# A change to a kernel

A Trainium2 kernel in raw Bass. Each change is traced through the code before it is run; then its result is given, and at the end why.

## The inputs

The reference program's inputs, by name, type and shape:

~~~text
x: float32 [32, 64, 1024]
cond_128: float32 [32, 128]
fside_S_0: float32 [64]
L0_cond_W0: float32 [128, 128]
L0_cond_b0: float32 [128]
L0_cond_W1: float32 [128, 128]
L0_cond_b1: float32 [128]
L0_cond_W2: float32 [128, 8]
L0_cond_b2: float32 [8]
L0_cond_weight: float32 [8, 64, 64, 1]
L0_cond_bias_k: float32 [8, 64]
L0_ffn_gate_w: float32 [1024, 8]
L0_ffn_expert_w: float32 [8, 1024, 1024]
L1_cond_weight: float32 [64, 16, 9]
L1_cond_c_weight: float32 [64, 128]
L1_ffn_weight: float32 [1024, 1024]
L1_ffn_lora_A: float32 [8, 1024, 16]
L1_ffn_lora_B: float32 [8, 16, 1024]
L1_ffn_gw1: float32 [32, 1024]
L1_ffn_gb1: float32 [32]
L1_ffn_ln_gamma: float32 [32]
L1_ffn_ln_beta: float32 [32]
L1_ffn_gw2: float32 [8, 32]
L1_ffn_gb2: float32 [8]
~~~

## The kernel

This version passes the check below. Parts that the changes do not touch are left out, as marked.

~~~python
from contextlib import ExitStack
import numpy as np
import concourse.bass as bass
from concourse import mybir
ALU = mybir.AluOpType
ACT = mybir.ActivationFunctionType
AX = mybir.AxisListType
F32 = mybir.dt.float32
F32R = mybir.dt.float32r
I32 = mybir.dt.int32
U32 = mybir.dt.uint32
P = 128
B, CH, H = 32, 64, 1024
N = B * CH
NT = N // P
E = 8
K8 = 8
SLOTS = 2 * NT + E - 1
HC = H // P
HALF = H // 2
R = 16
HG = 4 * E
TAPS, PAD = 9, 4
PH = 8
CP = P // PH
CQ = CH // CP
WINS = (TAPS - 1 + PH - 1) // PH + 1
MW = (H + 2 * PAD) // PH
# ... lines 29 to 40 stand in the diff
CREDIT, DMA_CREDIT = 1, 16
G1W = E * R + HG
def columns(widths):
    at, out = 0, {}
    for name, w in widths:
        out[name] = (at, at + w)
        at += w
    return out, at
CA, CA_W = columns([("emb", B), ("w0", P), ("w1", P), ("w2", K8), ("b0", 1), ("b1", 1), ("b2", K8), ("ident", P),
                    ("gate", HC * E), ("kbias", K8), ("half", 2), ("tri", P), ("ones", P), ("iota", P),
                    ("thr", NT - 1), ("cw", CH), ("fside", CH), ("tok", NT), ("pick", E)])
CB, CB_W = columns([("gb1", HG), ("gamma", HG), ("beta", HG), ("gb2", E), ("gw2", E * HG)])
class Chain:
    def __init__(self, eng, sem, base=0):
        self.eng, self.sem, self.base, self.n = eng, sem, base, 0
    def add(self, ins):
        ins.then_inc(self.sem, 1)
        self.n += 1
        return self.n
    def wait(self, n=None):
        self.eng.wait_ge(self.sem, self.base + (self.n if n is None else n))
    def link(self, ins):
        self.add(ins)
        self.wait()
ROW_OF = np.arange(P).reshape(2 * CQ, CP).T.reshape(-1)
def build(nc, x, x_t, kern, x_ph, consts_a, consts_b, expert_w, conv_w, down_w, lora_b, out):
    ctx = ExitStack()
    with ctx:
        def sb(name, shape, dt=F32):
            return ctx.enter_context(nc.sbuf_tensor(name, shape, dt))
        def sem(name):
            return ctx.enter_context(nc.semaphore(name))
        def dram(name, shape, dt=F32):
            return nc.dram_tensor(name, shape, dt, kind="Internal").ap()
        c0_d = dram("c0_scratch", [N, H])
        ctx_d = dram("ctx_scratch", [B, CH])
        y_d = dram("y_scratch", [(SLOTS + 1) * P, H])
        bank = [ctx.enter_context(nc.psum_tensor(f"bank{i}", [P, 512], F32)) for i in range(8)]
        ca = sb("ca", [P, CA_W])
        cb = sb("cb", [P, CB_W])
        conv_sb = sb("conv_sb", [P, WINS, CQ, P])
        down_sb = sb("down_sb", [P, HC, G1W])
        def c(name, rows=P):
            a, b = CA[name]
            return ca[0:rows, a:b]
# ... lines 86 to 88 left out
        with nc.sbuf_tensor("weights_1", [P, 2, HC, H], F32R) as weights_1:
            pass
        res = sb("res", [P, NT, H])
        weights = [sb("weights_0", [P, 2, HC, H], F32R), weights_1]
        w_hi = [w[:, 0] for w in weights]
        w_lo = [w[:, 1] for w in weights]
        with nc.sbuf_tensor("l_hi", [P, HC, P], F32R) as l_hi:
# ... lines 96 to 101 stand in the diff
        x_sb = [res[:, t, :] for t in range(NT)]
        xt_pair = [row(2 * p, 2).rearrange("p (j k m) -> p k j m", j=2, k=HC) for p in range(2)]
        c0_sb = [row(4), row(5)]
        kern_sb = row(4, 2).rearrange("p (o i) -> p o i", o=QO)
        oh_lo = row(7)[:, 0:4 * P].rearrange("p (m n) -> p m n", m=4)
        oh_hi = row(7)[:, 4 * P:8 * P].rearrange("p (m n) -> p m n", m=4)
        raw = [row(i) for i in range(4)]
        yo = row(5)
# ... lines 110 to 122 stand in the diff
        cmp = early[:, 2 * P:2 * P + E * (NT - 1)].rearrange("p (e t) -> p e t", e=E)
        aggb_t = early[:, 4 * P:4 * P + 2 * NT * K8].rearrange("p (t k) -> p t k", k=K8)
        aggb_q = early[:, 7 * P:7 * P + 2 * NT].rearrange("p (t q) -> p t q", q=2)
# ... lines 126 to 131 stand in the diff
        at_m = sb("at_m", [B, 1])
        at_n = sb("at_n", [B, 1])
        at_e = sb("at_e", [B, K8])
# ... lines 135 to 140 stand in the diff
        gsum = sb("gsum", [P, E])
        aggb = sb("aggb", [P, NT])
# ... lines 143 to 152 stand in the diff
        hi_i = sb("hi_i", [P, 4], I32)
        lo_f = sb("lo_f", [P, 4])
        hi_f = sb("hi_f", [P, 4])
        idx_all = sb("idx_all", [P, P], I32)
# ... lines 157 to 186 left out
        ixf2 = sb("ixf2", [P, 2])
        mx2_all = row(5)[:, 2 * NT:4 * NT].rearrange("p (t k) -> p t k", k=2)
        oh_all = row(5)[:, 4 * P:4 * P + 2 * NT * E].rearrange("p (t k e) -> p t k e", t=NT, k=2)
        acc2 = sb("acc2", [P, 2 * E])
# ... lines 191 to 198 stand in the diff
        s_kern = sem("s_kern")
        s_x = [sem(f"s_x_{t}") for t in range(NT)]
        s_raw0 = [sem(f"s_raw0_{j}") for j in range(2)]
        s_gred = sem("s_gred")
# ... lines 203 to 229 left out
        s_cst = [sem(f"s_cst_{j}") for j in range(2)]
# ... lines 231 to 252 left out
        s_y0 = sem("s_y0")
        s_y1 = sem("s_y1")
# ... lines 255 to 259 left out
        s_chC = sem("s_chC")
# ... lines 261 to 269 left out
        s_lora = sem("s_lora")
        s_cv = sem("s_cv")
        s_c1 = sem("s_c1")
        s_ch = sem("s_ch")
# ... lines 274 to 278 left out
        s_m0 = sem("s_m0")
        s_m1 = sem("s_m1")
        s_me0 = sem("s_me0")
        s_me1 = sem("s_me1")
        s_a2 = sem("s_a2")
        s_t2 = sem("s_t2")
# ... lines 285 to 288 left out
        s_twt = sem("s_twt")
        s_th = sem("s_th")
        s_tl = sem("s_tl")
        s_uh = sem("s_uh")
# ... lines 293 to 299 stand in the diff
            with eng.Fori(0, pairs) as pair:
                for odd in range(2):
                    e = pair * 2 + odd
                    first = eng.value_load(cum[0:1, bass.ds(e, 1)], min_val=0, max_val=SLOTS - 1)
                    end = eng.value_load(cum[0:1, bass.ds(e + 1, 1)], min_val=1, max_val=SLOTS)
                    second = eng.snap(first + 1)
                    body(first, e, odd, True)
                    with eng.Fori(second, end) as g:
                        body(g, e, odd, False)
        def turned(it):
            return it - sum(n < it for n in LOADED)
        def block(g, b):
            rows = slice(b * CH, (b + 1) * CH)
# ... lines 313 to 324 stand in the diff
            mlp = CA["ident"][1]
            sp.dma_start(ca[:, 0:mlp], consts_a[:, 0:mlp]).then_inc(s_mlp, 16)
            def load_x(t):
                sp.dma_start(x_sb[t], x[tile_rows(t), :]).then_inc(s_x[t], 16)
            def load_raw0(k):
                sp.dma_start(raw0[k % 2], expert_w[0, k, :, :]).then_inc(s_raw0[k % 2], 16)
# ... lines 331 to 339 left out
            for it in range(NT // 2):
                if it + 2 in LOADED:
                    sp.wait_ge(s_g, (it + 1) * QUAD)
                    n = LOADED.index(it + 2)
                    sp.dma_start(row(it % 2 * 2, 2), x_t[tile_rows(n), :]).then_inc(s_xtl[it % 2], 16)
                for j in range(2):
                    sp.wait_ge(s_cev[j], 2 * (it + 1))
                    sp.dma_start(c0_d[tile_rows(it * 2 + j), :], c0_sb[j]).then_inc(s_cst[j], 16)
                if 1 <= it < HC - 1:
                    sp.wait_ge(s_lo, it)
                    load_raw0(it + 1)
            def load_raw(e, half):
                for k in range(HC // 2):
                    sp.dma_start(raw[k], expert_w[e, half * (HC // 2) + k, :, :].rearrange("o p n -> p (o n)")).then_inc(s_raw[k], 16)
# ... lines 354 to 357 left out
            for j in range(2):
                sp.wait_ge(s_cst[j], 16 * (NT // 2) + DMA_CREDIT)
            sp.wait_ge(s_cum, 1)
            def late_loads():
                sp.wait_ge(s_mlp, 16)
                sp.wait_ge(s_const, 16)
                with sp.Fori(sp.snap(sp.value_load(cum[0:1, E - 1:E], min_val=E - 1, max_val=SLOTS - 1) + 1), SLOTS + 1) as g:
                    sp.dma_start(y_d[bass.ds(sp.snap(g * P), P), :], ca[:, 0:H]).then_inc(s_rest, 16)
                sp.dma_start(cb[:, :], consts_b).then_inc(s_late, 16)
                sp.dma_start(conv_sb[:, :, :, :], conv_w).then_inc(s_late, 16)
                sp.dma_start(down_sb[:, :, :], down_w).then_inc(s_late, 16)
# ... lines 369 to 374 left out
                for j in range(2):
                    sp.dma_start(x_first[j], x_ph[tile_rows(j), :]).then_inc(s_xf[j], 16)
            def expert(e, last, between=None):
                nxt = bass.ds(sp.snap(e * 1 + 1), 1)
                nxt2 = None if last else bass.ds(sp.snap(e * 1 + 2), 1)
                sp.wait_ge(s_lo, (e + 1) * HC + HC // 2)
# ... lines 381 to 383 left out
                if not last:
                    sp.wait_ge(s_lo, (e + 1) * HC + HC)
# ... lines 386 to 392 left out
            def load_res(t, at, j):
                sp.dma_start(res[:, bass.ds(at, 1), :].rearrange("p o n -> p (o n)"), x_ph[bass.ds(t, P), :]).then_inc(s_xr[j], 16)
            def spread_phases(rows, j):
                for q in range(PH):
                    a = q // (PH // 2)
                    sp.dma_start(x1p[j][q * CP:(q + 1) * CP, :, :, a:a + MW - 1].rearrange("c b u w -> c (b u) w"),
                                  rows[:, q * P:(q + 1) * P]).then_inc(s_rel[j], 16)
            def rearrange(at, j, x1, free):
                wait_apart(sp, s_x1, x1)
                wait_apart(sp, s_cv, free)
                spread_phases(res[:, bass.ds(at, 1), :].rearrange("p o n -> p (o n)"), j)
# ... lines 404 to 410 left out
            with sp.Fori(1, NT // 2 - 1) as i:
                at = [sp.snap(i * 2 + j) for j in range(2)]
                counts = [[sp.snap(i * 2 + j - 1), sp.snap((i * 2 + j - 1) * 2)] for j in range(2)]
                ahead = [(sp.snap((i * 2 + j + 2) * P), sp.snap(i * 2 + j + 2)) for j in range(2)]
                for j in range(2):
                    sp.wait_ge(s_xr[j], i * 16)
                    load_res(ahead[j][0], ahead[j][1], j)
                    rearrange(at[j], j, *counts[j])
            for t in range(NT - 2, NT):
# ... lines 420 to 432 stand in the diff
            pool.memset(bd[:, :, :], 0.0).then_inc(s_init, 1)
            pool.memset(pre[:, 0, :], 0.0).then_inc(s_init, 1)
            pool.memset(acc2[:, :], 0.0).then_inc(s_init, 1)
            pool.memset(cumf[:, 0:1], 0.0).then_inc(s_init, 1)
            pool.wait_ge(s_ids, 1)
            for j in range(2):
                pool.wait_ge(s_cst[j], 16 * (NT // 2) + DMA_CREDIT)
            def gather():
                pool.indirect_dma_start(xg, None, c0_d, bass.IndirectOffsetOnAxis(ap=idx[:, 0:1], axis=0)).then_inc(s_xg, 16)
# ... lines 442 to 444 left out
            pool.wait_ge(s_lo, HC)
            for j in range(2):
                pool.memset(x1p[j][0:P // 2, :, :, MW - 1:MW], 0.0).then_inc(s_pad, 1)
                pool.wait_ge(s_pad, 2 * j + 1)
                pool.memset(x1p[j][P // 2:P, :, :, 0:1], 0.0).then_inc(s_pad, 1)
# ... lines 450 to 452 left out
            def fetch_slots(e, start):
                first = pool.value_load(cum[0:1, bass.ds(e, 1)], min_val=0, max_val=SLOTS)
                count = pool.value_load(cnt[0:1, bass.ds(e, 1)], min_val=1, max_val=NT)
                with pool.Fori(start, count) as t:
                    g = first + t
                    pool.tensor_copy(idx[:, :], idx_all[:, bass.ds(pool.snap(e * NT + t), 1)]).then_inc(s_idx, 1)
                    wait_apart(pool, s_idx, g + 1)
                    wait_apart(pool, s_tb, g + CREDIT)
# ... lines 461 to 466 left out
            pool.indirect_dma_start(dump, None, c0_d.rearrange("n (a b) -> (n a) b", b=16),
                                    bass.IndirectOffsetOnAxis(ap=idx[:, 0:1], axis=0)).then_inc(s_xg, 16)
            pool.wait_ge(s_pall, 1)
            pool.wait_ge(s_lo, (E + 1) * HC)
            def take_places(t, j):
                pool.tensor_copy(pos_c[j][:, :], pos_all[:, bass.ds(t * 2, 2)]).then_inc(s_pc, 1)
                wait_apart(pool, s_pc, t + 1)
            def fetch(j):
                for k in range(2):
                    pool.indirect_dma_start(yg[j][:, k, :], None, y_d,
                                            bass.IndirectOffsetOnAxis(ap=pos_c[j][:, k:k + 1], axis=0)).then_inc(s_yg[j][k], 16)
# ... lines 478 to 480 left out
            wait_apart(pool, s_y0, (begun + 1) * 16 + DMA_CREDIT)
            wait_apart(pool, s_y1, (begun + 1) * 16 + DMA_CREDIT)
            fetch(0)
            second = pool.value_load(near[0:1, 0:1], min_val=E, max_val=SLOTS)
            wait_apart(pool, s_y0, second * 16 + DMA_CREDIT)
            wait_apart(pool, s_y1, second * 16 + DMA_CREDIT)
# ... lines 487 to 491 left out
            wait_apart(pool, s_y0, total * 16 + DMA_CREDIT)
            wait_apart(pool, s_y1, total * 16 + DMA_CREDIT)
# ... lines 494 to 501 left out
        def _(act):
# ... lines 503 to 512 left out
            def take_turned(it, n):
# ... lines 514 to 519 left out
                act.activation(xt_pair[it % 2][:, 4 * h:4 * h + 4, j, :],
                               bank[4][:, :].rearrange("p (k m) -> p k m", k=4), ACT.Copy).then_inc(s_xt, 1)
            def take_c0(it, j):
                act.wait_ge(s_c[j], it + 1)
                act.wait_ge(s_cst[j], it * 16 + DMA_CREDIT)
# ... lines 525 to 528 left out
            def round0(k):
                act.wait_ge(s_raw0[k % 2], (k // 2 + 1) * 16)
                act.activation(w_hi[0][:, k, :], raw0[k % 2], ACT.Copy).then_inc(s_hi, 1)
# ... lines 532 to 534 left out
            for g in range(QUAD // 2, QUAD):
                for b in range(2):
                    act.activation(*block(g, b), ACT.Copy).then_inc(s_bda, 1)
# ... lines 538 to 540 left out
            for it in range(NT // 2):
                last = it == NT // 2 - 1
# ... lines 543 to 550 left out
            def round_a(g):
                act.wait_ge(s_ta, g + 1)
                act.wait_ge(s_fa, g)
                act.activation(l_hi[:, 0:4, :], bank[2][:, :].rearrange("p (c m) -> p c m", c=4), ACT.Copy).then_inc(s_ha, 1)
            def round_b(g):
                act.wait_ge(s_tb, g + 1 + CREDIT)
                act.wait_ge(s_h1, g)
                act.activation(l_hi[:, 4:8, :], bank[3][:, :].rearrange("p (c m) -> p c m", c=4), ACT.Copy).then_inc(s_hb, 1)
            def round_w(e, odd, half):
                for k in range(HC // 2):
                    act.wait_ge(s_raw[k], e * 32 + (half + 1) * 16)
                    act.activation(w_hi[1 - odd][:, half * (HC // 2) + k, :], raw[k], ACT.Copy).then_inc(s_hi, 1)
# ... lines 563 to 567 left out
            def slot(g, e, odd, first):
                rows = bass.ds(act.snap(g * P), P)
# ... lines 570 to 572 left out
                act.wait_ge(s_y0, g * 16 + DMA_CREDIT)
                act.activation(yo[:, 0:HALF], bank[0][:, :], ACT.Copy).then_inc(s_e0, 1)
                act.wait_ge(s_e0, g + 1 + CREDIT)
                act.dma_start(y_d[rows, 0:HALF], yo[:, 0:HALF]).then_inc(s_y0, 16)
                round_a(g + 1)
                round_b(g + 1)
                act.wait_ge(s_y1, g * 16 + DMA_CREDIT)
                act.activation(yo[:, HALF:H], bank[1][:, :], ACT.Copy).then_inc(s_e1, 1)
                act.wait_ge(s_e1, g + 1 + CREDIT)
                act.dma_start(y_d[rows, HALF:H], yo[:, HALF:H]).then_inc(s_y1, 16)
# ... lines 583 to 585 left out
            act.wait_ge(s_x1f, 2)
            for j in range(2):
                act.activation(res[:, j, :], x_first[j], ACT.Copy).then_inc(s_home, 1)
            def round_c(t):
# ... lines 590 to 613 stand in the diff
            dve.wait_ge(s_mlp, 16)
            dve.wait_ge(s_pe0, 3)
            ch.link(dve.tensor_tensor(at_l[:, :], bank[7][0:B, 0:K8], c("b2", B), ALU.add))
            ch.link(dve.tensor_reduce(at_m[:, :], at_l[:, :], AX.X, ALU.max))
            dve.tensor_scalar(at_n[:, :], at_m[:, :], -1.0, None, ALU.mult).then_inc(s_sm, 1)
            dve.wait_ge(s_const, 16)
            dve.tensor_reduce(gl[:, :], c("gate").rearrange("p (c e) -> p e c", e=E), AX.X, ALU.add).then_inc(s_gred, 1)
# ... lines 621 to 638 left out
            ch.link(dve.tensor_tensor(aggb_q, aggb_q, c("half").unsqueeze(1).to_broadcast([P, NT, 2]), ALU.mult))
# ... lines 640 to 675 left out
            def route(ch, it):
# ... lines 677 to 695 left out
                dve.tensor_tensor(pre[:, it * 2 + 2, :], pre[:, it * 2 + 1, :], msk[:, 1, :], ALU.add).then_inc(s_m, 1)
# ... lines 697 to 699 left out
            def rest0(k):
                dve.wait_ge(s_hi, k + 1)
                dve.tensor_tensor(w_lo[0][:, k, :], raw0[k % 2], w_hi[0][:, k, :].bitcast(F32), ALU.subtract).then_inc(s_lo, 1)
# ... lines 703 to 733 left out
            def rest_a(g):
                dve.wait_ge(s_ha, g + 1)
                dve.tensor_tensor(l_lo[:, 0:4, :], bank[2][:, :].rearrange("p (c m) -> p c m", c=4),
                                  l_hi[:, 0:4, :].bitcast(F32), ALU.subtract).then_inc(s_la, 1)
            def rest_b(g):
                dve.wait_ge(s_hb, g + 1)
                dve.tensor_tensor(l_lo[:, 4:8, :], bank[3][:, :].rearrange("p (c m) -> p c m", c=4),
                                  l_hi[:, 4:8, :].bitcast(F32), ALU.subtract).then_inc(s_lb, 1)
            rest_a(0)
            rest_b(0)
            dve.tensor_tensor(wd[:, :], mx_all[:, :, 1], mx_all[:, :, 0], ALU.subtract).then_inc(s_wd, 1)
# ... lines 745 to 756 left out
            def rest_w(e, odd, half):
                for k in range(HC // 2):
                    at = half * (HC // 2) + k
                    dve.wait_ge(s_hi, e * HC + (HC + at + 1))
# ... lines 761 to 769 left out
            dve.wait_ge(s_lo, HC)
# ... lines 771 to 783 left out
            with dve.Fori(second, end) as g:
                rest_a(g)
                rest_b(g)
            ch = Chain(dve, s_x1h)
# ... lines 788 to 795 left out
            LC = 15
            def combine(ch, t, j, it):
                rows = res[:, bass.ds(t, 1), :].rearrange("p o n -> p (o n)")
                dve.wait_ge(s_xr[j], it * 16)
                dve.wait_ge(s_yg[j][0], (it + 1) * 16)
                w2 = w_all[:, bass.ds(t, 1), :].rearrange("p o k -> p (o k)")
                ch.link(dve.scalar_tensor_tensor(rows, yg[j][:, 0, :], w2[:, 0:1], rows,
                                                 ALU.mult, ALU.add))
# ... lines 804 to 821 stand in the diff
                down = down_all[:, bass.ds(t, 1), :].rearrange("p o n -> p (o n)")
                dve.tensor_copy(down, bank[2][:, 0:E * R])
                dve.tensor_tensor(hb[:, :], bank[2][:, E * R:G1W], d("gb1"), ALU.add).then_inc(s_g1e, 1)
                wait_apart(dve, s_g1e, t + 1 + CREDIT)
                ch.add(dve.bn_stats(st[:, :], hb[:, :]))
                wait_apart(dve, s_chC, ch.base + ch.n)
                ch.link(dve.bn_aggr(mv[:, :], st[:, :]))
                dve.tensor_scalar(ve[:, :], mv[:, 1:2], LN_EPS, None, ALU.add).then_inc(s_ve, 1)
                dve.wait_ge(s_sd, t + 1)
                ch.link(dve.reciprocal(rs[:, :], sd[:, :]))
                ch.link(dve.tensor_scalar(hn[:, :], hb[:, :], mv[:, 0:1], rs[:, 0:1], ALU.subtract, ALU.mult))
                ch.link(dve.tensor_tensor(hb[:, :], hn[:, :], d("gamma"), ALU.mult))
                ch.link(dve.tensor_tensor(hn[:, :], hb[:, :], d("beta"), ALU.add))
                ch.link(dve.scalar_tensor_tensor(hp[:, :, :], hn[:, :].unsqueeze(1).to_broadcast([P, E, HG]), 0.0,
                                                 d("gw2").rearrange("p (e h) -> p e h", e=E), ALU.max, ALU.mult))
                ch.link(dve.tensor_reduce(gl[:, :], hp[:, :, :], AX.X, ALU.add))
                ch.add(dve.tensor_tensor(gt[:, :], gl[:, :], d("gb2"), ALU.add))
                wait_apart(dve, s_chC, ch.base + ch.n)
                ch.link(dve.max(mx2[:, :], gt[:, :]))
                ch.add(dve.tensor_copy(mx2_all[:, bass.ds(t, 1), :].rearrange("p o k -> p (o k)"), mx2[:, 0:2]))
                ch.link(dve.max_index(ix2[:, :], mx2[:, :], gt[:, :]))
                ch.link(dve.tensor_copy(ixf2[:, :], ix2[:, 0:2]))
                ohv = oh_all[:, bass.ds(t, 1), :, :].rearrange("p o k e -> p (o k) e")
                ch.link(dve.tensor_tensor(ohv, c("iota")[:, 0:E].unsqueeze(1).to_broadcast([P, 2, E]),
                                          ixf2[:, :].unsqueeze(2).to_broadcast([P, 2, E]), ALU.is_equal))
# ... lines 847 to 878 stand in the diff
            ch.link(dve.tensor_scalar(ws[:, :], we[:, :], 1.0, None, ALU.add))
            ch.link(dve.reciprocal(g2[:, :, 0], ws[:, :]))
            ch.link(dve.tensor_tensor(g2[:, :, 1], we[:, :], g2[:, :, 0], ALU.mult))
            dve.wait_ge(s_t2, 1)
# ... lines 883 to 889 left out
            for q in range(TQ):
                rows = down_all[:, q * TG:(q + 1) * TG, :].rearrange("p t (e r) -> p (t e) r", r=R)
                w = w2_all[:, q * TG:(q + 1) * TG, :].rearrange("p t e -> p (t e)").unsqueeze(2).to_broadcast([P, TG * E, R])
                dve.scalar_tensor_tensor(rows, rows, ALPHA, w, ALU.mult, ALU.mult).then_inc(s_tw, 1)
            for h in range(2):
# ... lines 895 to 916 stand in the diff
            ident = c("ident")
            gatec = c("gate").rearrange("p (c e) -> p c e", c=HC)
            pe.wait_ge(s_mlp, 16)
# ... lines 920 to 924 left out
            def turn_x(it, n):
# ... lines 926 to 932 left out
                for k in range(4):
                    at = (4 * h + k) * P
                    mm = pe.transpose(bank[4][:, k * P:(k + 1) * P], x_sb[t][:, at:at + P], ident)
                mm.then_inc(s_t, 1)
            def gate_products(it):
# ... lines 938 to 943 left out
                for k in range(HC):
                    at = k % QUAD * QP
                    mm = pe.matmul(bank[6][at:at + E, 0:2 * P], gatec[:, k, :], xt_pair[it % 2][:, k],
                                   start=(k < QUAD), stop=(k >= HC - QUAD))
                    if k >= HC - QUAD:
                        mm.then_inc(s_g, 1)
            def turn_gate(it):
# ... lines 951 to 953 left out
                for j in range(2):
                    mm = pe.matmul(bank[5][:, G_AT + j * E:G_AT + (j + 1) * E], gt_sb[:, j * P:(j + 1) * P], c("pick"),
                                   start=True, stop=True)
                mm.then_inc(s_gg, 1)
            def mix(it, j, h):
# ... lines 959 to 963 left out
                mm = pe.matmul(bank[2 * j + h][:, :], bd[:, t, :], x_sb[t][:, h * HALF:(h + 1) * HALF], start=True, stop=True)
                if h == 1:
                    mm.then_inc(s_c[j], 1)
            def logits(it):
                pe.wait_ge(s_gev, it + 1)
                for j in range(2):
                    mm = pe.matmul(bank[5][:, L_AT + j * E:L_AT + (j + 1) * E], bd[:, it * 2 + j, :], g_sb[:, j * E:(j + 1) * E],
                                   start=True, stop=True)
                mm.then_inc(s_l, 1)
# ... lines 973 to 977 left out
            def lists(it, first, last):
                pe.wait_ge(s_hot, it + 1)
                for m in range(4):
                    mm = pe.matmul(bank[7][:, 0:P], oh_lo[:, m, :], oh_hi[:, m, :], start=(first and m == 0), stop=(last and m == 3))
                mm.then_inc(s_list, 1)
# ... lines 983 to 1000 left out
            for o in range(QO):
                for g in range(QUAD):
                    rows = slice(g * QP, g * QP + K8)
                    mm = pe.matmul(bank[g][:, o * B:(o + 1) * B],
                                   kern_sb[rows, o, :],
                                   att_t[rows, :], start=True, stop=True)
            mm.then_inc(s_pe0, 1)
# ... lines 1008 to 1010 left out
            for it in range(NT // 2):
                last = it == NT // 2 - 1
# ... lines 1013 to 1023 left out
                if not last:
                    turn_x(it + 1, 2)
                mix(it, 1, 1)
                if not last:
# ... lines 1028 to 1030 left out
                if not last:
# ... lines 1032 to 1035 left out
            pe.matmul(bank[4][:, 0:E], ones, pre[:, NT, :], start=True, stop=True).then_inc(s_cnt, 1)
            for j in range(2):
                pe.wait_ge(s_cev[j], NT)
            def transposes(g):
                pe.wait_ge(s_xg, (g + 1) * 16)
                for half, (bk, s) in enumerate(((2, s_ta), (3, s_tb))):
                    for k in range(4):
                        at = half * 4 + k
                        mm = pe.transpose(bank[bk][:, k * P:(k + 1) * P], xg[:, at * P:(at + 1) * P], ident)
# ... lines 1045 to 1054 stand in the diff
                    pe.wait_ge(s_lo, (e + 1) * HC)
                pe.wait_ge(s_e0, g + CREDIT)
                pe.wait_ge(s_la, g + 1)
                for k in range(HC):
                    if k == 4:
                        pe.wait_ge(s_lb, g + 1)
                    mm = product(k, bank[0], w_hi[odd], w_lo[odd], 0)
                mm.then_inc(s_h0, 1)
                transposes(g + 1)
                pe.wait_ge(s_e1, g + CREDIT)
                for k in range(HC):
                    mm = product(k, bank[1], w_hi[odd], w_lo[odd], 1)
                    if k == 3:
                        mm.then_inc(s_fa, 1)
                mm.then_inc(s_h1, 1)
# ... lines 1070 to 1076 stand in the diff
                for b in range(2):
                    for u in range(CQ):
# ... lines 1079 to 1138 stand in the diff
    a = np.zeros((P, CA_W), f)
    b = np.zeros((P, CB_W), f)
    def put(to, where, name, v):
        lo, hi = where[name]
        to[:, lo:hi] = np.reshape(v, (-1, hi - lo)) if np.ndim(v) else v
    put(a, CA, "emb", i["cond_128"].T)
# ... lines 1145 to 1149 left out
    put(a, CA, "b2", np.broadcast_to(i["L0_cond_b2"], (P, K8)))
    put(a, CA, "gate", i["L0_ffn_gate_w"].reshape(HC, P, E).transpose(1, 0, 2).reshape(P, -1))
    channel = np.arange(CH).reshape(CQ, CP).T.reshape(-1)
    kern = i["L0_cond_weight"][..., 0][:, channel].reshape(K8, QUAD, QO, CH).transpose(1, 0, 2, 3)
    put(a, CA, "kbias", i["L0_cond_bias_k"].T[ROW_OF % CH])
    put(a, CA, "half", ROW_OF[:, None] // CH == np.arange(2))
    put(a, CA, "ident", np.eye(P, dtype=f))
    put(a, CA, "tri", np.triu(np.ones((P, P), f), 1))
    put(a, CA, "ones", np.ones((P, P), f))
    put(a, CA, "iota", np.broadcast_to(np.arange(P, dtype=f), (P, P)))
    put(a, CA, "thr", np.broadcast_to(np.arange(1, NT, dtype=f) * P, (P, NT - 1)))
    put(a, CA, "cw", i["L1_cond_c_weight"].T)
# ... lines 1162 to 1171 left out
    conv = np.zeros((PH, CP, WINS, CQ, PH, CP), f)
    for qi in range(PH):
        for qo in range(PH):
            for k in range(WINS):
                tap = PH * k + (qi + PAD) % PH - qo
                if 0 <= tap < TAPS:
                    for g in range(CH // per):
                        u, at = divmod(g * per, CP)
                        s = slice(at, at + per)
                        conv[qi, s, k, u, qo, s] = w[g * per:(g + 1) * per, :, tap].T
    def to_phases(m):
        return np.ascontiguousarray(m.reshape(*m.shape[:-1], P, PH).swapaxes(-1, -2)).reshape(m.shape)
    def by_phase(m):
        return m.reshape(MC, P, PH, -1).transpose(1, 0, 2, 3).reshape(P, HC, -1)
    down = np.concatenate([by_phase(i["L1_ffn_lora_A"].transpose(1, 0, 2).reshape(H, E * R)),
                           by_phase(i["L1_ffn_gw1"].T)], axis=2)
    x = i["x"].reshape(N, H)
    return {
        "x": x,
        "x_t": np.concatenate([x.reshape(NT // 2, 2, P, HC, P)[n].transpose(3, 0, 2, 1).reshape(P, -1) for n in LOADED]),
        "kern": np.concatenate([kern, kern], axis=3).reshape(QUAD, K8, QO * P),
# ... lines 1193 to 1200 stand in the diff
    }
def kernel(**inputs):
    import concourse.bacc as bacc
    from concourse.bass_utils import run_bass_kernel_spmd
    nc = bacc.Bacc("TRN2", target_bir_lowering=False, num_devices=1)
    laid = lay_out({k: np.asarray(v) for k, v in inputs.items()})
    arrays, args = {}, []
    for name in INPUTS:
        a = np.ascontiguousarray(laid[name])
        arrays[f"in_{name}"] = a
        args.append(nc.dram_tensor(f"in_{name}", a.shape, mybir.dt.from_np(a.dtype), kind="ExternalInput").ap())
    out = nc.dram_tensor("out_0", (N, H), F32, kind="ExternalOutput").ap()
    build(nc, *args, out)
    r = run_bass_kernel_spmd(nc, [arrays], core_ids=[0])
    return r.results[0]["out_0"].reshape(B, CH, H)
~~~

## The check

Each version is built for the chip and then run in the instruction-level simulator with its race detector on. The run must end, and the outputs must be finite and agree with the reference within bounds. A version can fail by a data race, a semaphore race, a deadlock, NaN or inf, wrong values, a read of memory that it has not written, or a refusal by the build. The simulator fills memory that was never written with NaN and refuses most reads of bytes that still belong to an earlier tile.

## Change 1, to the kernel above

~~~diff
--- before.py
+++ after.py
@@ -29,12 +29,13 @@
 MC = H // PH // P
 CAPACITY = int(3.0 * N / E)
 ALPHA = 1.0 / R
-RING = 4
 TQ = NT * P // HALF
 TG = NT // TQ
 LN_EPS = 1e-5
 QUAD = 4
 QP = P // QUAD
+SPARE = 600
+EARLY_UPS = 11
 LOADED = [2, 3, 4, 5, 6, 7]
 G_AT, L_AT, R_AT = 0, 2 * E, 4 * E
 QO = CH // QUAD
@@ -96,6 +97,9 @@
             with nc.sbuf_tensor("l_lo", [P, HC, P], F32R) as l_lo:
                 pass
         bd = sb("bd", [P, NT, P])
+        with nc.sbuf_tensor("lead", [P, 6 * H], F32):
+            with nc.sbuf_tensor("twt_lo", [P, TQ, HALF], F32R) as twt_lo:
+                pass
         work = sb("work", [P, 8 * H])
         def row(i, n=1):
             return work[:, i * H:(i + n) * H]
@@ -110,13 +114,17 @@
         xg = row(4)
         yg = [row(0, 2).rearrange("p (k n) -> p k n", k=2),
               row(2, 2).rearrange("p (k n) -> p k n", k=2)]
-        ring = [row(j) for j in range(RING)]
-        c1 = row(4).rearrange("p (c m) -> p c m", c=HC)
+        c1_rows = [row(n).rearrange("p (c m) -> p c m", c=HC) for n in (4, 0, 2)]
         down_all = row(6, 2).rearrange("p (t n) -> p t n", t=NT)
         x_first = [row(6), row(7)]
-        lora_sb = row(0)
+        lora_sb = row(1)
+        with nc.sbuf_tensor("twt_hi", [P, TQ, HALF], F32R) as twt_hi:
+            pass
         x1p = [sb(f"x1p_{j}", [P, 2, CQ, MW]) for j in range(2)]
         raw0 = [row(6), x1p[0][:, :, :, :].rearrange("p b u w -> p (b u w)")[:, 0:H]]
+        with nc.sbuf_tensor("up_hi", [P, 2, HALF], F32R) as up_hi:
+            with nc.sbuf_tensor("up_lo", [P, 2, HALF], F32R) as up_lo:
+                pass
         ctxb = sb("ctxb", [P, B, CH])
         early = ctxb[:, :, :].rearrange("p n o -> p (n o)")
         sel = early[:, 0:2 * NT * E].rearrange("p (t e) -> p t e", e=E)
@@ -126,6 +134,8 @@
         gt_sb = early[:, 8 * P:10 * P]
         att_rep = early[0:B, 10 * P:11 * P]
         warm = sb("warm", [P, 2])
+        with nc.sbuf_tensor("first_out", [P, H], F32) as first_out:
+            pass
         h0 = sb("h0", [P, B])
         h1 = sb("h1", [P, B])
         at_l = sb("at_l", [B, K8])
@@ -135,6 +145,9 @@
         at_s = sb("at_s", [B, 1])
         at_r = sb("at_r", [B, 1])
         att = sb("att", [B, K8])
+        mx_all = sb("mx_all", [P, NT, 8])
+        pre = sb("pre", [P, NT + 1, E])
+        sb("spare", [P, SPARE])
         scratch = sb("scratch", [P, E * HG])
         attx = scratch[0:B, :].rearrange("p (n k) -> p n k", k=K8)
         att_t = sb("att_t", [P, B])
@@ -143,10 +156,8 @@
         g_sb = sb("g_sb", [P, 2 * E])
         lg = sb("lg", [P, 2, E])
         ix = sb("ix", [P, 2, 8], U32)
-        mx_all = sb("mx_all", [P, NT, 8])
         oh = sb("oh", [P, 2, 2, E])
         msk = sb("msk", [P, 2, E])
-        pre = sb("pre", [P, NT + 1, E])
         rk = sb("rk", [P, 2, 2, E])
         pos_s = sb("pos_s", [P, 4], I32)
         lo_i = sb("lo_i", [P, 4], I32)
@@ -191,8 +202,6 @@
         allow = sb("allow", [P, 2 * E])
         g2 = row(5)[:, 0:2 * NT].rearrange("p (t k) -> p t k", k=2)
         w2_all = row(5)[:, 6 * P:6 * P + NT * E].rearrange("p (t e) -> p t e", e=E)
-        up_hi, up_lo = w_hi[0][:, 0:2, 0:HALF], w_lo[0][:, 0:2, 0:HALF]
-        twt_hi, twt_lo = w_hi[0][:, 2:2 + TQ, 0:HALF], w_lo[0][:, 2:2 + TQ, 0:HALF]
         s_apart = sem("s_apart")
         s_mlp = sem("s_mlp")
         s_const = sem("s_const")
@@ -293,7 +302,7 @@
         s_ul = sem("s_ul")
         s_up = sem("s_up")
         s_fin = sem("s_fin")
-        s_out = [sem(f"s_out_{j}") for j in range(RING)]
+        s_out = sem("s_out")
         tile_rows = lambda t: bass.ds(t * P, P)
         program = ctx.enter_context(nc.Block())
         def slots(eng, body, pairs=E // 2):
@@ -313,12 +322,18 @@
             to = bd[rows, :, :].rearrange("i t (c b u) -> i t c b u", b=2, u=CQ)[:, :, g * QUAD:(g + 1) * QUAD, b, :]
             made = bank[g][rows, :].rearrange("i (c u t b) -> i t c u b", u=CQ, t=NT, b=2)[:, :, :, :, b]
             return to, made
+        def c1_of(t):
+            return c1_rows[max(t - (NT - 3), 0)] if isinstance(t, int) else c1_rows[0]
+        def result(t):
+            if isinstance(t, int):
+                return res[:, t - 1, :] if t > 0 else first_out[:, :]
+            return res[:, bass.ds(t - 1, 1), :].rearrange("p o n -> p (o n)")
         def wait_apart(eng, sem_, value):
             eng.wait_ge(sem_, value)
             eng.sem_inc(s_apart, 1)
         @program.sync
         def _(sp):
-            for credited in (s_y0, s_y1, s_cst[0], s_cst[1], *s_out):
+            for credited in (s_y0, s_y1, s_cst[0], s_cst[1]):
                 sp.sem_inc(credited, DMA_CREDIT)
             for credited in (s_e0, s_e1, s_tb, s_g1e, s_me0, s_me1, s_a2):
                 sp.sem_inc(credited, CREDIT)
@@ -420,13 +435,20 @@
                 rearrange(t, t % 2, t - 1, (t - 1) * 2)
                 if t == NT - 2:
                     sp.dma_start(lora_sb, lora_b).then_inc(s_lora, 16)
-            with sp.Fori(0, NT // RING) as i:
-                rows = [bass.ds(sp.snap((i * RING + j) * P), P) for j in range(RING)]
-                for j in range(RING):
-                    sp.wait_ge(s_fin, (i * RING + j) * 2 + 2)
-                    sp.dma_start(out[rows[j], :].rearrange("(m c) n -> c m n", c=CP), ring[j]).then_inc(s_out[j], 16)
-            for j in range(RING):
-                sp.wait_ge(s_out[j], 16 * (NT // RING) + DMA_CREDIT)
+            def store(t, cols):
+                to = out[tile_rows(t), cols].rearrange("(m c) n -> c m n", c=CP)
+                sp.dma_start(to, result(t)[:, cols]).then_inc(s_out, 16)
+            for t in range(EARLY_UPS):
+                sp.wait_ge(s_fin, 2 * (t + 1))
+                store(t, slice(0, H))
+            sp.wait_ge(s_me0, NT + CREDIT)
+            store(NT - 1, slice(0, HALF))
+            for t in range(EARLY_UPS, NT - 1):
+                sp.wait_ge(s_fin, 2 * (t + 1))
+                store(t, slice(0, H))
+            sp.wait_ge(s_me1, NT + CREDIT)
+            store(NT - 1, slice(HALF, H))
+            sp.wait_ge(s_out, 16 * (NT + 1))
         @program.gpsimd
         def _(pool):
             pool.memset(att_rep, 0.0).then_inc(s_init, 1)
@@ -590,24 +612,29 @@
                 act.wait_ge(s_c1, (t + 1) * 2)
                 act.wait_ge(s_m1, t)
                 for h in range(2):
-                    act.activation(l_hi[:, h * 4:(h + 1) * 4, :], c1[:, h * 4:(h + 1) * 4, :], ACT.Copy).then_inc(s_ch, 1)
+                    act.activation(l_hi[:, h * 4:(h + 1) * 4, :], c1_of(t)[:, h * 4:(h + 1) * 4, :], ACT.Copy).then_inc(s_ch, 1)
             def root(t):
                 act.wait_ge(s_ve, t + 1)
                 act.activation(sd[:, :], ve[:, :], ACT.Sqrt).then_inc(s_sd, 1)
             round_c(0)
             root(0)
-            with act.Fori(1, NT) as t:
+            with act.Fori(1, NT - 3) as t:
                 round_c(t)
                 root(t)
+            round_c(NT - 3)
+            for t in range(NT - 3, NT):
+                root(t)
+            act.wait_ge(s_lora, 16)
+            act.wait_ge(s_c1, NT * 2)
+            for h in range(2):
+                act.activation(up_hi[:, h, :], lora_sb[:, h * HALF:(h + 1) * HALF], ACT.Copy).then_inc(s_uh, 1)
+            round_c(NT - 2)
             act.wait_ge(s_d2, 1)
             act.activation(we[:, :], wd[:, :], ACT.Exp).then_inc(s_ex2, 1)
-            act.wait_ge(s_m0, NT)
-            act.wait_ge(s_lora, 16)
-            for h in range(2):
-                act.activation(up_hi[:, h, :], lora_sb[:, h * HALF:(h + 1) * HALF], ACT.Copy).then_inc(s_uh, 1)
             for q in range(TQ):
                 act.wait_ge(s_twt, q + 1)
                 act.activation(twt_hi[:, q, :], bank[4 + q][:, :], ACT.Copy).then_inc(s_th, 1)
+            round_c(NT - 1)
         @program.vector
         def _(dve):
             ch = Chain(dve, s_dve0)
@@ -804,18 +831,19 @@
                 wait_apart(dve, s_yg[j][1], (it + 1) * 16)
                 dve.scalar_tensor_tensor(rows, yg[j][:, 1, :], w2[:, 1:2], rows, ALU.mult, ALU.add).then_inc(s_x1, 1)
             def take_conv(t):
-                out4 = c1.rearrange("p k (o b u) -> p b u k o", b=2, u=CQ)
+                at = 6 if isinstance(t, int) and t == NT - 1 else 4
+                out4 = c1_of(t).rearrange("p k (o b u) -> p b u k o", b=2, u=CQ)
                 for b in range(2):
                     dve.wait_ge(s_cv, t * 2 + b + 1)
                     if b == 0 and not isinstance(t, int):
                         dve.wait_ge(s_cl, t * 2)
                     add = ctxb[:, bass.ds(t * 2 + b, 1), :].rearrange("p n (u o) -> p (n u) o", u=CQ)
-                    ps = bank[4 + b][:, :].rearrange("p (u k o) -> p u k o", u=CQ, k=HC)
+                    ps = bank[at + b][:, :].rearrange("p (u k o) -> p u k o", u=CQ, k=HC)
                     dve.tensor_tensor(out4[:, b], ps, add.unsqueeze(2).to_broadcast([P, CQ, HC, CP]), ALU.add).then_inc(s_c1, 1)
             def rest_c(t):
                 for h in range(2):
                     dve.wait_ge(s_ch, t * 2 + h + 1)
-                    dve.tensor_tensor(l_lo[:, h * 4:(h + 1) * 4, :], c1[:, h * 4:(h + 1) * 4, :],
+                    dve.tensor_tensor(l_lo[:, h * 4:(h + 1) * 4, :], c1_of(t)[:, h * 4:(h + 1) * 4, :],
                                       l_hi[:, h * 4:(h + 1) * 4, :].bitcast(F32), ALU.subtract).then_inc(s_cl, 1)
             def gate(ch, t):
                 dve.wait_ge(s_g1, t + 1)
@@ -847,32 +875,46 @@
                 acc2v = acc2[:, :].rearrange("p (k e) -> p k e", k=2)
                 dve.wait_ge(s_a2, t + CREDIT)
                 dve.tensor_tensor(acc2v, acc2v, ohv, ALU.add).then_inc(s_a2, 1)
-            def take_main(t):
-                rows = res[:, bass.ds(t, 1), :].rearrange("p o n -> p (o n)")
-                for h, (s, done) in enumerate(((s_m0, s_me0), (s_m1, s_me1))):
-                    dve.wait_ge(s, t + 1)
-                    half = rows[:, h * HALF:(h + 1) * HALF]
-                    dve.tensor_tensor(half, bank[h][:, :], half, ALU.add).then_inc(done, 1)
+            def take_main(t, halves=range(2)):
+                rows = res[:, bass.ds(t, 1), :].rearrange("p o (q w) -> p (o w) q", q=PH)
+                to = result(t).rearrange("p (w q) -> p w q", q=PH)
+                for h in halves:
+                    w = slice(h * P // 2, (h + 1) * P // 2)
+                    dve.wait_ge((s_m0, s_m1)[h], t + 1)
+                    dve.tensor_tensor(to[:, w, :], bank[h][:, :].rearrange("p (w q) -> p w q", q=PH), rows[:, w, :],
+                                      ALU.add).then_inc((s_me0, s_me1)[h], 1)
             ch = Chain(dve, s_chC)
             take_conv(0)
             dve.wait_ge(s_home, 2)
-            with dve.Fori(0, NT // 2 - 1) as i:
+            def step(ch, t, j, it):
+                rest_c(t)
+                combine(ch, t + 2, j, it + 1)
+                gate(ch, t)
+                take_conv(t + 1)
+                take_main(t)
+            for t in range(2):
+                step(ch, t, t, 0)
+            with dve.Fori(1, NT // 2 - 2) as i:
                 ch = Chain(dve, s_chC, i * (2 * LC))
                 for j in range(2):
-                    t = i * 2 + j
-                    rest_c(t)
-                    combine(ch, t + 2, j, i + 1)
-                    gate(ch, t)
-                    take_conv(t + 1)
-                    take_main(t)
+                    step(ch, i * 2 + j, j, i)
                 assert ch.n == 2 * LC, ch.n
-            ch = Chain(dve, s_chC, (NT // 2 - 1) * 2 * LC)
+            ch = Chain(dve, s_chC, (NT // 2 - 2) * 2 * LC)
+            t = NT - 4
+            rest_c(t)
+            for j in range(2):
+                combine(ch, NT - 2 + j, j, NT // 2 - 1)
+            gate(ch, t)
+            take_conv(t + 1)
+            take_main(t)
+            rest_c(NT - 3)
+            gate(ch, NT - 3)
+            take_conv(NT - 2)
+            take_conv(NT - 1)
+            gate(ch, NT - 2)
+            gate(ch, NT - 1)
+            take_main(NT - 3)
             rest_c(NT - 2)
-            gate(ch, NT - 2)
-            take_conv(NT - 1)
-            take_main(NT - 2)
-            rest_c(NT - 1)
-            gate(ch, NT - 1)
             ch = Chain(dve, s_chD)
             dve.tensor_tensor(wd[:, :], mx2_all[:, :, 1], mx2_all[:, :, 0], ALU.subtract).then_inc(s_d2, 1)
             dve.wait_ge(s_ex2, 1)
@@ -895,22 +937,23 @@
                 dve.wait_ge(s_uh, h + 1)
                 dve.tensor_tensor(up_lo[:, h, :], lora_sb[:, h * HALF:(h + 1) * HALF], up_hi[:, h, :].bitcast(F32),
                                   ALU.subtract).then_inc(s_ul, 1)
-            take_main(NT - 1)
+            take_main(NT - 2)
             for q in range(TQ):
                 dve.wait_ge(s_th, q + 1)
                 dve.tensor_tensor(twt_lo[:, q, :], bank[4 + q][:, :], twt_hi[:, q, :].bitcast(F32),
                                   ALU.subtract).then_inc(s_tl, 1)
-            with dve.Fori(0, NT // RING) as i:
-                for j in range(RING):
-                    t = i * RING + j
-                    rows = res[:, bass.ds(t, 1), :].rearrange("p o (q w) -> p (o w) q", q=PH)
-                    to = ring[j].rearrange("p (w q) -> p w q", q=PH)
-                    dve.wait_ge(s_out[j], i * 16 + DMA_CREDIT)
-                    for h in range(2):
-                        dve.wait_ge(s_up, t * 2 + h + 1)
-                        w = slice(h * P // 2, (h + 1) * P // 2)
-                        dve.tensor_tensor(to[:, w, :], bank[2 * (1 - j % 2) + h][:, :].rearrange("p (w q) -> p w q", q=PH),
-                                          rows[:, w, :], ALU.add).then_inc(s_fin, 1)
+            rest_c(NT - 1)
+            def take_up(t):
+                for h in range(2):
+                    half = result(t)[:, h * HALF:(h + 1) * HALF]
+                    dve.wait_ge(s_up, t * 2 + h + 1)
+                    dve.tensor_tensor(half, bank[2 + t % 3 * 2 + h][:, :], half, ALU.add).then_inc(s_fin, 1)
+            for t in range(EARLY_UPS):
+                take_up(t)
+            take_main(NT - 1, [0])
+            for t in range(EARLY_UPS, NT - 1):
+                take_up(t)
+            take_main(NT - 1, [1])
         @program.tensor
         def _(pe):
             ones = c("ones")
@@ -1045,10 +1088,10 @@
                     mm.then_inc(s, 1)
             transposes(0)
             pe.wait_ge(s_cum, 1)
-            def product(k, to, wh, wl, cols):
+            def product(k, to, wh, wl, cols, more=False):
                 for n, (a, b) in enumerate(((l_lo, wh), (l_hi, wh), (l_hi, wl))):
                     mm = pe.matmul(to[:, :], a[:, k, :], b[:, k, cols * HALF:(cols + 1) * HALF],
-                                   start=(k == 0 and n == 0), stop=(k == HC - 1 and n == 2))
+                                   start=(k == 0 and n == 0), stop=(k == HC - 1 and n == 2 and not more))
                 return mm
             def slot(g, e, odd, first):
                 if first:
@@ -1070,7 +1113,7 @@
             slots(pe, slot)
             total = pe.value_load(cum[0:1, E:E + 1], min_val=E, max_val=SLOTS)
             pe.wait_ge(s_late, 64)
-            def conv(j, landed, free):
+            def conv(j, landed, free, to=4):
                 pe.wait_ge(s_rel[j], landed)
                 if free is not None:
                     pe.wait_ge(s_c1, free)
@@ -1079,60 +1122,73 @@
                         for m in range(MC):
                             at = (u * MC + m) * P
                             for k in range(WINS):
-                                mm = pe.matmul(bank[4 + b][:, at:at + P], x1p[j][:, b, u, m * P + k:(m + 1) * P + k],
+                                mm = pe.matmul(bank[to + b][:, at:at + P], x1p[j][:, b, u, m * P + k:(m + 1) * P + k],
                                                conv_sb[:, k, u, :], start=(k == 0), stop=(k == WINS - 1))
                     mm.then_inc(s_cv, 1)
             def down(t):
                 pe.wait_ge(s_c1, (t + 1) * 2)
                 pe.wait_ge(s_g1e, t + CREDIT)
                 for k in range(HC):
-                    mm = pe.matmul(bank[2][:, 0:G1W], c1[:, k, :], down_sb[:, k, :], start=(k == 0), stop=(k == HC - 1))
+                    mm = pe.matmul(bank[2][:, 0:G1W], c1_of(t)[:, k, :], down_sb[:, k, :], start=(k == 0), stop=(k == HC - 1))
                 mm.then_inc(s_g1, 1)
-            def main(t, last=False):
-                for h, (s, done) in enumerate(((s_m0, s_me0), (s_m1, s_me1))):
-                    if last and h == 1:
-                        pe.wait_ge(s_a2, NT + CREDIT)
-                        pe.matmul(bank[2][:, 0:2 * E], ones, acc2[:, :], start=True, stop=True).then_inc(s_t2, 1)
-                    pe.wait_ge(done, t + CREDIT)
+            def up(t, to, h, start):
+                q, at = t // TG, (t % TG) * P
+                for n, (a, b) in enumerate(((twt_lo, up_hi), (twt_hi, up_hi), (twt_hi, up_lo))):
+                    mm = pe.matmul(to[:, :], a[:, q, at:at + P], b[:, h, :], start=(start and n == 0), stop=(n == 2))
+                return mm
+            def main(t, halves=range(2), more=False):
+                for h in halves:
+                    pe.wait_ge((s_me0, s_me1)[h], t + CREDIT)
                     for k in range(HC):
                         if h == 0 and k % 4 == 0:
                             pe.wait_ge(s_cl, t * 2 + k // 4 + 1)
-                        mm = product(k, bank[h], w_hi[0], w_lo[0], h)
-                    mm.then_inc(s, 1)
+                        mm = product(k, bank[h], w_hi[0], w_lo[0], h, more)
+                    if more:
+                        mm = up(t, bank[h], h, False)
+                    mm.then_inc((s_m0, s_m1)[h], 1)
             pe.wait_ge(s_pad, 4)
             conv(0, PH * 16, None)
             pe.wait_ge(s_e0, total + CREDIT)
             pe.wait_ge(s_e1, total + CREDIT)
             pe.wait_ge(s_ha, total + 1)
             wait_apart(pe, s_hb, total + 1)
-            with pe.Fori(0, NT // 2 - 1) as i:
+            with pe.Fori(0, NT // 2 - 2) as i:
                 for j in range(2):
                     down(i * 2 + j)
                     conv(1 - j, (i + 1 + j) * (PH * 16), (i * 2 + j + 1) * 2)
                     main(i * 2 + j)
+            down(NT - 4)
+            conv(1, (NT // 2 - 1) * (PH * 16), (NT - 3) * 2)
+            main(NT - 4)
+            down(NT - 3)
+            conv(0, NT // 2 * (PH * 16), (NT - 2) * 2)
+            conv(1, NT // 2 * (PH * 16), None, 6)
             down(NT - 2)
-            conv(1, NT // 2 * (PH * 16), (NT - 1) * 2)
+            down(NT - 1)
+            main(NT - 3)
+            pe.wait_ge(s_a2, NT + CREDIT)
+            pe.matmul(bank[2][:, 0:2 * E], ones, acc2[:, :], start=True, stop=True).then_inc(s_t2, 1)
             main(NT - 2)
-            down(NT - 1)
-            main(NT - 1, True)
             for q in range(TQ):
                 pe.wait_ge(s_tw, q + 1)
                 for t in range(q * TG, (q + 1) * TG):
                     mm = pe.transpose(bank[4 + q][:, (t % TG) * P:(t % TG + 1) * P], down_all[:, t, :], ident)
                 mm.then_inc(s_twt, 1)
+            def ups(tiles):
+                for t in tiles:
+                    if t % TG == 0:
+                        pe.wait_ge(s_tl, t // TG + 1)
+                    if t in (1, 2):
+                        pe.wait_ge(s_tl, 2 * t)
+                    if t >= 3:
+                        pe.wait_ge(s_fin, (t - 2) * 2)
+                    for h in range(2):
+                        up(t, bank[2 + t % 3 * 2 + h], h, True).then_inc(s_up, 1)
             pe.wait_ge(s_ul, 2)
-            for t in range(NT):
-                q, at = t // TG, (t % TG) * P
-                if t % TG == 0:
-                    pe.wait_ge(s_tl, q + 1)
-                if t == 1:
-                    pe.wait_ge(s_me1, NT + CREDIT)
-                if t >= 2:
-                    pe.wait_ge(s_fin, (t - 1) * 2)
-                for h in range(2):
-                    for n, (a, b) in enumerate(((twt_lo, up_hi), (twt_hi, up_hi), (twt_hi, up_lo))):
-                        mm = pe.matmul(bank[2 * (1 - t % 2) + h][:, :], a[:, q, at:at + P], b[:, h, :], start=(n == 0), stop=(n == 2))
-                    mm.then_inc(s_up, 1)
+            ups(range(EARLY_UPS))
+            main(NT - 1, [0], True)
+            ups(range(EARLY_UPS, NT - 1))
+            main(NT - 1, [1], True)
 INPUTS = ["x", "x_t", "kern", "x_ph", "consts_a", "consts_b", "expert_w", "conv_w", "down_w", "lora_b"]
 def lay_out(i):
     f = np.float32
@@ -1193,8 +1249,8 @@
         "consts_a": a,
         "consts_b": b,
         "x_ph": to_phases(x).reshape(NT, P, H)[:, ROW_OF].reshape(N, H),
-        "expert_w": to_phases(np.concatenate([i["L0_ffn_expert_w"].reshape(E, HC, P, H),
-                                              by_phase(i["L1_ffn_weight"].T).transpose(1, 0, 2)[None]])),
+        "expert_w": np.concatenate([to_phases(i["L0_ffn_expert_w"].reshape(E, HC, P, H)),
+                                    by_phase(i["L1_ffn_weight"].T).transpose(1, 0, 2)[None]]),
         "conv_w": conv.reshape(P, WINS, CQ, P),
         "down_w": down,
         "lora_b": i["L1_ffn_lora_B"].reshape(E * R, H),
~~~

### Trace

1. The hunks in the diff's order.
- Constants: `RING` removed, `SPARE = 600`, `EARLY_UPS = 11` added.
- Overlay `lead`/`twt_lo` under `work`.
- `ring` removed; `c1_rows` in rows 4, 0, 2; `lora_sb` moves to row 1.
- Overlays `twt_hi` (at `x1p`), `up_hi`/`up_lo` (at `ctxb`), `first_out` (before `h0`).
- `mx_all`, `pre` moved up and `spare` added, before `scratch`.
- `twt_*`/`up_*` leave `w_hi[0]` and `w_lo[0]`; `s_out` becomes one semaphore.
- `c1_of`, `result`; the stores on SP.
- ACT's tail order; `take_conv` banks 6/7; `take_main` into `result(t)`; DVE's tail and `take_up`.
- PE's `more`, `up`, `main`, `ups` and tail.
- Host layout: last `expert_w` block loses `to_phases`.

2. `twt_lo`: `lead` is 6·4096 B, so `twt_lo` (4·512·4 = 8192 B) lies on rows 6 and 7, which are `down_all`. Does q's write hit unread `down_all`? Each q covers 2048 B, exactly tiles 4q..4q+3. DVE waits `s_th` q+1, ACT waits `s_twt` q+1, and that comes from the last transpose of those tiles. Closed.

3. `twt_hi` (8192 B) covers `x1p_0` (2·4·129·4 = 4128 B) and part of `x1p_1`. The last conv is issued before the transposes on PE, whose matmuls, the Trainium skill's TensorE page states, complete in program order. ACT waits `s_twt`, so those reads are over.

4. `up_hi`/`up_lo` (4096 B each) exactly cover `ctxb` (32·64·4 = 8192 B). ACT waits `act.wait_ge(s_c1, NT * 2)` = 32, which is all 16 `take_conv` calls with two increments each. `up_lo` is written after `s_uh`. Closed.

5. `lora_sb` on row 1 is `yg[0][:, 1]`. SP loads it after `rearrange(14, 0, 13, 26)`, which waits `s_x1` ≥ 13; tiles 2..14 make 13, so `combine(14)`, the last reader of `yg[0]`, is done. `c1` of 14 in row 0 and of 15 in row 2 are written by DVE after `combine(14)` and `combine(15)`, both run at t = 12.

6. DVE trips: t = 0, 1 unrolled with base 0; the loop i = 1..5 covers 2..11 with base 30i; the tail starts at base 180 for t = 12. `combine(NT-2+j, j, 7)` matches seven loads per parity. Skipped `s_cl` wait for integer t: `take_conv(1)` overwrites row 4 after `rest_c(0)` on DVE. Between them `gate(0)` waits `s_g1`, so PE is done reading, and its chained links wait on later DVE instructions; the VectorE queue is strict FIFO. Closed.

7. Can the tail deadlock? PE: down 12, conv 13 (`s_rel[1]` ≥ 7·128), main 12, down 13, conv 14 (`s_c1` ≥ 28), conv 15 to banks 6/7, down 14, down 15, main 13. SP's spread for 15 needs `s_x1` ≥ 14 (both combines at t = 12) and `s_cv` ≥ 28 (conv 13). DVE: gate 13, `take_conv` 14 and 15, gate 14 and 15, `take_main(13)`, `rest_c(14)`. ACT: round 13 (`s_m1` ≥ 13), roots 13..15, `up_hi`, round 14 (`s_m1` ≥ 14). Down 15 needs `s_g1e` from gate 14; gate 14's root precedes ACT's `s_c1` wait. Every wait has an earlier source, so this runs through.

8. Later tail: the `s_t2` matmul waits `s_a2` ≥ 17, after gate 15 has read bank 2. Main 14 needs `s_cl` 30, from `rest_c(14)`. Transposes use banks 4..7, free after down 15's `s_c1` ≥ 32. ACT then does Exp, four `twt_hi`, round 15 (`s_m1` ≥ 15, main 14). DVE: `take_main(14)`, `twt_lo`, `rest_c(15)`. No cycle.

9. `ups`: t = 0 uses banks 2/3 after `s_tl` ≥ 1; t = 1 banks 4/5 after 2; t = 2 banks 6/7 after 4; t = 3 returns to 2/3 after `s_fin` ≥ 2. t = 10 waits `s_fin` ≥ 16, so tile 7 is out of the same banks. Main 15 keeps the group open with `more`, and `up(..., False)` adds to it: nothing else touches banks 0/1 between. No bank is shared at once.

10. Stores: 11 + 1 + 4 + 1 = 17 on `s_out`, and the end waits 16·17. `s_me0` ≥ 17 is credit 1 plus 16 tiles. `result(15)` is `res[14]` and `result(14)` is `res[13]`, so nothing collides. The phase order is consistent: main's columns are now natural, `take_main` reads `rows` as (q w) and writes (w q), and `up` was natural already.

11. `first_out` needs 1024 floats = 4096 B from the address of `h0`. What follows, in order: `h0` 128, `h1` 128, `at_l` 32, `at_m` 4, `at_n` 4, `at_e` 32, `at_s` 4, `at_r` 4, `att` 32 = 368 B; `mx_all` 16·8·4 = 512; `pre` 17·8·4 = 544; `spare` 600·4 = 2400. The sum is 3824 B. Does per-tensor padding make up 272 B? With padding to 32 B the four 4-byte tensors gain 112 B: 3936 B, still 160 B short (a spare of 640 would fill it exactly). Only a coarser padding such as 64 B (4224 B) would cover it, and no printed line shows that. So the last 40 floats (68 unpadded) of `first_out` lie on the start of `scratch`.

12. Is `scratch` live after `first_out` is written? It is `[P, E * HG]`, 256 floats, the exact size of `hp[:, :, :]`, which `gate` writes as E by HG. The line defining `hp` is left out; the size and name make a view of `scratch` the natural reading, since `attx` needs only B rows.

13. Under that reading: `step(0)` runs `take_main(0)`, writing all of `first_out`. Then `gate(1)` writes `hp`, and gates 2..15 repeat it. `take_up(0)` comes after all of them and adds bank 3 to `first_out[:, 512:1024]`, whose columns 984..1023 now hold products of gate 15. SP then stores them into tile 0 of `out`. All these writes are DVE's, its chained links wait on later DVE instructions between them, and the store waits `s_fin`, so nothing is unordered; the values are finite but wrong.

14. `mx_all` and `pre` under `first_out` were read only in routing, in the count matmul and for the first `wd`, all before layer 1. That overlay is harmless.

15. Weighing: the schedule, banks and counts close. The one fault is the 600-float filler, which leaves `first_out` reaching into `scratch`; it occurs on every schedule unless padding is coarser than 32 B or `hp` lives elsewhere. Forecast: the run ends and the last columns of the first tile disagree with the reference.

Verdict before the run: it gives wrong values (chance of passing: 32 in 100).

### Result

The version read memory that it had not written, or went out of bounds.

~~~text
RuntimeError: Attempt to read data for sbuf tensor first_out (id: 26) accessed memory that's potentially conflicting with
  - scratch (line 71, 
~~~

## Trying a fix

Steps 11 to 13 found it: the message's `first_out` (id 26) conflicts with `scratch`; it is cut after line 71, the allocation helper. `SPARE = 600` leaves 3824 B unpadded where 4096 B are needed. Enlarging the filler supplies the missing 272 B.

~~~diff
--- before.py
+++ after.py
@@ -35,5 +35,5 @@
 QUAD = 4
 QP = P // QUAD
-SPARE = 600
+SPARE = 668
 EARLY_UPS = 11
 LOADED = [2, 3, 4, 5, 6, 7]
~~~

With 668 floats the filler is 2672 B, and `h0` through `spare` sum to 4096 B even without padding, so `scratch` starts past `first_out`. Every later tensor moves up 272 B. The printed large tensors leave room below the usable 208 KiB, though the left-out ones are not counted. A second fault may hide behind this read in the tail, whose bank, count and order checks close in the trace. Chance of passing: 82 in 100.

The patched version passed the check.

The pass confirms that a larger filler removes the conflict; it does not settle the padding, and the patched version was not run on a chip. The patch cures the overlap, adds no ordering and gives up no part of the change, only some SBUF. "Missing 272 B" and "moves up 272 B" hold without padding; with 32 B padding the shortage is 160 B and the spare grows by 288 B.

## Why change 1 failed

The deciding rule is the check's own refusal of a read of bytes that still belong to another tile. Before the change the results went to `ring` rows of `work`, and no tensor was overlaid on `h0` and its followers. That refusal belongs to the simulator; on a chip `take_up(0)` would likely add bank 3 to values left in `scratch`, so the last columns of output tile 0 would be wrong (not run).

The trace in hindsight. Steps 11 to 13 reach the real overlap. The forecast went wrong in step 13, which ends "the values are finite but wrong", and in step 15, "the run ends". Both assumed that the simulator lets `take_up(0)` read `half` from `first_out` after `scratch` had been written there. The refusal stops the run before any value is compared with the reference. "Wrong values" describes what a chip would likely do, not what this checker reports first.

Step 11's sums hold. Its 32 B padding is not stated in the code, and the patched version does not decide it, since its filler is long enough with or without that padding. That `gate` writes `scratch` through `hp` stays likely, because the line that defines `hp` is left out. The trace named no second fault, and the patched version showed none.

To carry over. When a tensor is overlaid on a run of smaller ones by address, add their padded bytes up to the next live tensor; if the overlaid tensor is longer than that sum and the shared bytes are rewritten through the other tensor before a read, expect this simulator to refuse the read before it compares values.
